# A change to a kernel

A Trainium2 kernel in raw Bass. Each change is traced through the code before it is run; then its result is given, and at the end why.

## The inputs

From the reference program:

~~~python
kernel_name = 'mk_decoder_postln_d1_seqx_r8_88a288'
~~~

The reference program's inputs, by name, type and shape:

~~~text
x: float32 [32, 64, 128]
ctx_1024: float32 [32, 64, 128]
mask_BxS2_fk1: float32 [32, 64]
L0_attn_W_aiv: float32 [128, 3072]
L0_attn_decay_bias: float32 [1024]
L0_attn_W_mix: float32 [1024, 128]
L0_attn_b_mix: float32 [128]
L0_xattn_Wp: float32 [128, 128]
L0_xattn_bp: float32 [128]
L0_ffn_routing_W: float32 [8, 128]
L0_ffn_expert_bias: float32 [8]
L0_ffn_sW1: float32 [128, 64]
L0_ffn_sb1: float32 [64]
L0_ffn_sW2: float32 [64, 128]
L0_ffn_sb2: float32 [128]
L0_ffn_rW1: float32 [8, 128, 64]
L0_ffn_rb1: float32 [8, 64]
L0_ffn_rW2: float32 [8, 64, 128]
L0_ffn_rb2: float32 [8, 128]
~~~

## The kernel

This version passes the check below.

~~~python
import concourse.bass as bass
from concourse import mybir
from contextlib import ExitStack
def decoder_layer(nc, x, ctx_in, mask, w_aiv, decay_bias, w_mix, b_mix, wp, bp, routing_w,
                  expert_bias, s_w1, s_b1, s_w2, s_b2, r_w1, r_b1, r_w2, r_b2, out):
    F32, BF16, U32 = mybir.dt.float32, mybir.dt.bfloat16, mybir.dt.uint32
    ALU, ACT, AXX = mybir.AluOpType, mybir.ActivationFunctionType, mybir.AxisListType.X
    B, S, D = x.shape
    P = 128
    SEQ_T = P // S
    TILES = B * S // P
    TG = 4
    GROUPS = TILES // TG
    TOK = TG * P
    SEQ_G = TG * SEQ_T
    REC = w_mix.shape[0]
    CT = REC // P
    PAD = S + 1
    LEN = SEQ_G * PAD
    NH = 16
    DK = D // NH
    HH = NH // 2
    PAIRS = HH // 2
    UNITS = 2 * TG
    VC = DK + 1
    E, HID = r_b1.shape
    MT = E * HID // P
    EPS, TINY, CLAMP = 1e-5, 1e-10, 1e-4
    GSTART = 1.0 / TINY
    NEG = -1e9
    with ExitStack() as stack:
        def sb(name, shape, dt=F32):
            return stack.enter_context(nc.sbuf_tensor(name, shape, dt))
        def sem(name):
            return stack.enter_context(nc.semaphore(name))
        x_nat = sb("x_nat", [P, TILES, D])
        ctx_nat = sb("ctx_nat", [P, TILES, D])
        ctx_key = sb("ctx_key", [P, B, D])
        waiv_sb = sb("waiv_sb", [P, 3, REC])
        wmix_sb = sb("wmix_sb", [P, CT, D])
        w1_sb = sb("w1_sb", [P, (E + 1) * HID])
        w2_sb = sb("w2_sb", [P, MT + 1, D])
        b2_sb = sb("b2_sb", [E + 1, D])
        wp_nat = sb("wp_nat", [P, D])
        wpT = sb("wpT", [P, D])
        rw_nat = sb("rw_nat", [E, D])
        rwT = sb("rwT", [P, E])
        NV = CT + MT + 1 + TILES
        R_B1, R_MASK = CT, CT + MT + 1
        vec_rows = sb("vec_rows", [NV, P])
        vec = sb("vec", [P, NV])
        mask_rows = sb("mask_rows", [B, SEQ_T, S])
        mask_key = sb("mask_key", [P, B])
        mask_pair = sb("mask_pair", [SEQ_T, TILES, S])
        key_bias = sb("key_bias", [SEQ_T, TILES, S], BF16)
        row_bias = sb("row_bias", [1, 2 * D + E])
        bias_bc = sb("bias_bc", [P, 2 * D + E])
        ones_row = sb("ones_row", [1, P])
        ident = sb("ident", [P, P])
        kmask = sb("kmask", [P, HH])
        sel = sb("sel", [E + 1, MT, P])
        ind = sb("ind", [SEQ_T, P], BF16)
        iota_i = sb("iota_i", [P, TG * E], mybir.dt.int32)
        iota_f = sb("iota_f", [P, TG, E])
        restart = sb("restart", [P, LEN])
        xT = sb("xT", [P, TILES * P])
        cT = sb("cT", [P, TILES, P])
        a_buf = sb("a_buf", [P, CT, LEN])
        q_buf = sb("q_buf", [P, CT, LEN])
        h_buf = sb("h_buf", [P, CT, LEN])
        iv_buf = sb("iv_buf", [P, CT, TOK])
        r1 = sb("r1", [P, TG, D])
        x1 = sb("x1", [P, TG, D])
        x1T = sb("x1T", [P, TOK])
        kexp = [sb(f"kexp{n}", [P, HH, P]) for n in range(2)]
        v2 = [sb(f"v2{n}", [P, SEQ_T, HH, 2 * VC]) for n in range(TG)]
        prob = [sb(f"prob{n}", [P, HH * S]) for n in range(2)]
        probT = [sb(f"probT{n}", [P, HH * S]) for n in range(2)]
        smax = sb("smax", [P, 2, HH])
        mask_q = sb("mask_q", [P, TG])
        rden = sb("rden", [P, 2, NH])
        rdenm = sb("rdenm", [P, 2, NH])
        attn = sb("attn", [P, TG, D])
        attnT = sb("attnT", [P, TOK])
        r2 = sb("r2", [P, TG, D])
        x2 = sb("x2", [P, TG, D])
        x2T = sb("x2T", [P, TOK])
        lg = sb("lg", [P, TG, E])
        top = sb("top", [P, TG, 8])
        top_i = sb("top_i", [P, TG, 8], U32)
        top_f = sb("top_f", [P, TG, 8])
        rt = [sb(f"rt{n}", [P, TG, E]) for n in range(12)]
        cf = sb("cf", [P, TG, E + 1])
        cfT = sb("cfT", [E + 1, TOK])
        hs = sb("hs", [P, MT + 1, TOK])
        hw = ctx_nat[:, :, :].rearrange("p (m t) d -> p m (t d)", m=MT)
        r3 = sb("r3", [P, TG, D])
        y_out = sb("y_out", [P, TG, D])
        norm_sb = {n: (sb(f"st{n}", [P, TG, 6]), sb(f"mv{n}", [P, TG, 2]),
                       sb(f"ln{n}", [P, TG]), sb(f"rstd{n}", [P, TG])) for n in (1, 2, 3)}
        bank = [stack.enter_context(nc.psum_tensor(f"bank{n}", [P, 512], F32)) for n in range(8)]
        ZA, ZI, ZV, MIX, SC0, SC1, TR, PV = bank
        x_in = [sem(f"x_in{g}") for g in range(GROUPS)]
        ctx_in_s = [sem(f"ctx_in{g}") for g in range(GROUPS)]
        key_in = sem("key_in")
        waiv_in = [sem(f"waiv_in{n}") for n in range(4)]
        small_in = sem("small_in")
        w_in = sem("w_in")
        out_done = sem("out_done")
        ident_made = sem("ident_made")
        const_made = sem("const_made")
        pool_step = sem("pool_step")
        dve_const = sem("dve_const")
        prep_tr = sem("prep_tr")
        prep_copied = sem("prep_copied")
        xb_made = sem("xb_made")
        za_ready, zi_ready, zv_ready = sem("za_ready"), sem("zi_ready"), sem("zv_ready")
        a_made, i_made, a2_made, s_made = sem("a_made"), sem("i_made"), sem("a2_made"), sem("s_made")
        a_clamped, iv_made, g_made = sem("a_clamped"), sem("iv_made"), sem("g_made")
        sig_made, u_made, h_made = sem("sig_made"), sem("u_made"), sem("h_made")
        mix_ready = sem("mix_ready")
        res_made = {n: sem(f"res_made{n}") for n in (1, 2, 3)}
        st_made = {n: sem(f"st_made{n}") for n in (1, 2, 3)}
        mv_made = {n: sem(f"mv_made{n}") for n in (1, 2, 3)}
        dev_made = {n: sem(f"dev_made{n}") for n in (1, 2, 3)}
        rstd_made = {n: sem(f"rstd_made{n}") for n in (1, 2, 3)}
        xn_made = {n: sem(f"xn_made{n}") for n in (1, 2, 3)}
        x1T_ready, x1T_made = sem("x1T_ready"), sem("x1T_made")
        kexp_made, v2_made = sem("kexp_made"), sem("v2_made")
        score_ready, max_made, shifted = sem("score_ready"), sem("max_made"), sem("shifted")
        exp_made, pT_ready, pT_made, pv_ready = sem("exp_made"), sem("pT_ready"), sem("pT_made"), sem("pv_ready")
        rden_made, rdenm_made, attn_made = sem("rden_made"), sem("rdenm_made"), sem("attn_made")
        maskq_made = sem("maskq_made")
        attnT_ready, attnT_made, wp_ready = sem("attnT_ready"), sem("attnT_made"), sem("wp_ready")
        x2T_ready, x2T_made = sem("x2T_ready"), sem("x2T_made")
        lg_ready, lg_made = sem("lg_ready"), sem("lg_made")
        top_made, topi_made, topf_made = sem("top_made"), sem("topi_made"), sem("topf_made")
        nabs_made, expl_made, ln1p_made = sem("nabs_made"), sem("expl_made"), sem("ln1p_made")
        route_step = sem("route_step")
        sp_made, act_made, cf_made = sem("sp_made"), sem("act_made"), sem("cf_made")
        cfT_ready, cfT_made = sem("cfT_ready"), sem("cfT_made")
        cb_ready, hid_ready, silu_made, hw_made = sem("cb_ready"), sem("hid_ready"), sem("silu_made"), sem("hw_made")
        y_ready = sem("y_ready")
        w_in_act = sem("w_in_act")
        kb_made = sem("kb_made")
        pick_step = sem("pick_step")
        eps_col = sb("eps_col", [P, 1])
        PREP = ["vec", "mask", "x0", "wp", "rw", "bias"] + [f"x{g}" for g in range(1, GROUPS)] + \
               [f"c{g}" for g in range(GROUPS)]
        prep_at = lambda name: PREP.index(name) + 1
        prep_bank = lambda n: (SC0, SC1, TR, PV)[n % 4]
        PREP_BIAS, PREP_ALL = prep_at("bias"), len(PREP)
        PREP_X = [prep_at(f"x{g}") for g in range(GROUPS)]
        EARLY = prep_at("x0")
        SMALL = 12
        DVE_CONSTS = 8
        ROUTE = 5
        PICK = 6
        seqs = lambda buf, ct: buf[:, ct, :].rearrange("p (s k) -> p s k", k=PAD)[:, :, 1:PAD]
        flat = lambda ap: ap.rearrange("p t d -> p (t d)")
        toks = lambda ap: ap.rearrange("p (s k) -> p s k", k=S)
        tile = lambda ap, t: ap[:, t * P:(t + 1) * P]
        def head_start(engine, *sems):
            for s in sems:
                engine.sem_inc(s, 1)
        def groups(engine, body):
            body(0, None)
            with engine.Fori(1, GROUPS) as i:
                body(i, i - 1)
            body(None, GROUPS - 1)
        block = stack.enter_context(nc.Block())
        @block.sync
        def _(sp):
            sp.sem_inc(out_done, 16)
            tok = lambda a: a.rearrange("(t b) s d -> (b s) t d", b=SEQ_T)
            w3 = w_aiv.rearrange("d (p c) -> d p c", p=3)
            sp.dma_start(x_nat[:, 0:TG, :], tok(x)[:, 0:TG, :]).then_inc(x_in[0], 16)
            for n in range(4):
                cols = slice(n * REC // 4, (n + 1) * REC // 4)
                sp.dma_start(waiv_sb[:, :, cols], w3[:, :, cols]).then_inc(waiv_in[n], 16)
            for g in range(1, GROUPS):
                ts = slice(g * TG, (g + 1) * TG)
                sp.dma_start(x_nat[:, ts, :], tok(x)[:, ts, :]).then_inc(x_in[g], 16)
            for g in range(GROUPS):
                ts = slice(g * TG, (g + 1) * TG)
                sp.dma_start(ctx_nat[:, ts, :], tok(ctx_in)[:, ts, :]).then_inc(ctx_in_s[g], 16)
            for half in range(2):
                sp.dma_start(ctx_key[half * S:(half + 1) * S, :, :],
                             ctx_in.rearrange("b s d -> s b d")).then_inc(key_in, 16)
            sp.dma_start(w1_sb[:, 0:E * HID].rearrange("d (e h) -> d e h", e=E),
                         r_w1.rearrange("e d h -> d e h")).then_inc(w_in, 16)
            sp.dma_start(w1_sb[:, E * HID:], s_w1).then_inc(w_in, 16)
            sp.dma_start(w2_sb[:, 0:MT, :], r_w2.rearrange("(m e) h d -> (e h) m d", e=2)).then_inc(w_in, 16)
            sp.dma_start(w2_sb[0:HID, MT, :], s_w2).then_inc(w_in, 16)
            sp.dma_start(b2_sb[0:E, :], r_b2).then_inc(w_in, 16)
            sp.dma_start(b2_sb[E:E + 1, :], s_b2.rearrange("(a d) -> a d", a=1)).then_inc(w_in, 16)
            out_t = out.rearrange("(t b) s d -> (b s) t d", b=SEQ_T)
            def store(gA, gB):
                if gB is None:
                    return
                sp.wait_ge(xn_made[3], gB * TG + TG + 1)
                sp.dma_start(out_t[:, bass.ds(gB * TG, TG), :], y_out[:, :, :]).then_inc(out_done, 16)
            with sp.Fori(0, GROUPS) as g:
                store(None, g)
            sp.wait_ge(out_done, 16 * GROUPS + 16)
        @block.gpsimd
        def _(pool):
            head_start(pool, v2_made)
            steps = [0]
            def step(ins):
                steps[0] += 1
                ins.then_inc(pool_step, 1)
                pool.wait_ge(pool_step, steps[0])
            step(nc.gpsimd.memset(ident[:, :], 0.0))
            nc.gpsimd.affine_select(out=ident[:, :], in_=ident[:, :], compare_op=ALU.not_equal, fill=1.0, base=0,
                                    pattern=[[-1, P]], channel_multiplier=1).then_inc(ident_made, 1)
            for half in range(2):
                km = kmask[half * S:(half + 1) * S, :]
                step(nc.gpsimd.memset(km, float(DK) ** -0.5))
                step(nc.gpsimd.affine_select(out=km, in_=km, compare_op=ALU.is_ge, fill=0.0, base=0,
                                             pattern=[[-DK, HH]], channel_multiplier=1))
                step(nc.gpsimd.affine_select(out=km, in_=km, compare_op=ALU.is_ge, fill=0.0, base=DK - 1,
                                             pattern=[[DK, HH]], channel_multiplier=-1))
            step(nc.gpsimd.memset(sel[:, :, :], 0.0))
            nc.gpsimd.affine_select(out=sel[:, :, :].rearrange("e m (b h) -> e m b h", b=2),
                                    in_=sel[:, :, :].rearrange("e m (b h) -> e m b h", b=2),
                                    compare_op=ALU.not_equal, fill=1.0, base=0,
                                    pattern=[[-2, MT], [-1, 2], [0, HID]], channel_multiplier=1).then_inc(const_made, 1)
            step(nc.gpsimd.memset(ind[:, :], 0.0))
            nc.gpsimd.affine_select(out=ind[:, :].rearrange("b (c q) -> b c q", c=SEQ_T),
                                    in_=ind[:, :].rearrange("b (c q) -> b c q", c=SEQ_T),
                                    compare_op=ALU.not_equal, fill=1.0, base=0,
                                    pattern=[[-1, SEQ_T], [0, S]], channel_multiplier=1).then_inc(const_made, 1)
            nc.gpsimd.iota(iota_i[:, :], pattern=[[0, TG], [1, E]], base=0, channel_multiplier=0).then_inc(const_made, 1)
            for n in range(TG):
                step(nc.gpsimd.memset(v2[n][:, :, :, :], 0.0))
                step(nc.gpsimd.memset(v2[n][0:S, :, :, DK:VC], 1.0))
                step(nc.gpsimd.memset(v2[n][S:P, :, :, VC + DK:2 * VC], 1.0))
            for g in range(GROUPS):
                pool.wait_ge(prep_copied, PREP_BIAS)
                pool.wait_ge(prep_copied, PREP_X[g])
                xg = x_nat[:, g * TG:(g + 1) * TG, :]
                nc.gpsimd.tensor_tensor(xg, xg, bias_bc[:, None, 0:D].to_broadcast([P, TG, D]),
                                        ALU.add).then_inc(xb_made, 1)
            pool.wait_ge(prep_copied, PREP_ALL)
            pool.wait_ge(key_in, 32)
            with pool.Fori(0, GROUPS) as g:
                for t in range(TG):
                    n = t % 2
                    pool.wait_ge(score_ready, g * UNITS + max(0, 2 * (t - 1)) + 1)
                    pool.wait_ge(v2_made, 2 * (g * TG + t) + 1)
                    nc.gpsimd.tensor_tensor(kexp[n][:, :, :],
                                            cT[:, bass.ds(g * TG + t, 1), :].to_broadcast([P, HH, P]),
                                            kmask[:, :, None].to_broadcast([P, HH, P]), ALU.mult).then_inc(kexp_made, 1)
                    pool.wait_ge(pv_ready, g * UNITS + 1)
                    pool.wait_ge(kexp_made, g * TG + t + 1)
                    for half in range(2):
                        if half:
                            pool.wait_ge(v2_made, 2 * (g * TG + t) + 1 + 1)
                        rows = slice(half * S, (half + 1) * S)
                        seq = bass.ds((g * TG + t) * SEQ_T, SEQ_T)
                        src = ctx_key[rows, seq, :].rearrange("k b (n h d) -> k b n h d", h=2, d=DK)[:, :, :, half, :]
                        nc.gpsimd.tensor_tensor(v2[t][rows, :, :, half * VC:half * VC + DK], src,
                                                mask_key[rows, seq][:, :, None, None].to_broadcast([S, SEQ_T, HH, DK]),
                                                ALU.mult).then_inc(v2_made, 1)
        @block.tensor
        def _(pe):
            def prep(n):
                name, to = PREP[n], prep_bank(n)
                if n >= 4:
                    pe.wait_ge(prep_copied, n - 3)
                if name == "vec":
                    pe.wait_ge(small_in, 16 * SMALL)
                    pe.wait_ge(dve_const, 1)
                    last = nc.tensor.transpose(to[:, 0:NV], vec_rows[:, :], ident[0:NV, 0:NV])
                elif name == "mask":
                    last = nc.tensor.transpose(to[:, 0:B], mask_rows[:, :, :].rearrange("b c s -> b (c s)"), ident[0:B, 0:B])
                elif name == "wp":
                    last = nc.tensor.transpose(to[:, 0:D], wp_nat[:, :], ident[:, :])
                elif name == "rw":
                    last = nc.tensor.transpose(to[:, 0:E], rw_nat[:, :], ident[0:E, 0:E])
                elif name == "bias":
                    pe.wait_ge(dve_const, 2)
                    last = nc.tensor.matmul(to[:, 0:2 * D + E], ones_row[:, :], row_bias[:, :], start=True, stop=True)
                else:
                    src, came = (x_nat, x_in) if name[0] == "x" else (ctx_nat, ctx_in_s)
                    g = int(name[1:])
                    pe.wait_ge(came[g], 16)
                    for t in range(TG):
                        last = nc.tensor.transpose(tile(to, t), src[:, g * TG + t, :], ident[:, :])
                last.then_inc(prep_tr, 1)
            def project(g, ct):
                if isinstance(g, int):
                    pe.wait_ge(waiv_in[ct // 2], 16)
                for p, (z, ready) in enumerate(((ZA, za_ready), (ZI, zi_ready), (ZV, zv_ready))):
                    if not (isinstance(g, int) and ct == 0):
                        pe.wait_ge((a_made, i_made, iv_made)[p], g * CT + ct)
                    if not isinstance(g, int) and ct == 0:
                        if p < 2:
                            pe.wait_ge(hw_made, (g - 1) * MT + 1)
                        else:
                            pe.wait_ge(res_made[3], g - 1 + 1)
                    nc.tensor.matmul(z[:, :], waiv_sb[:, p, ct * P:(ct + 1) * P], xT[:, bass.ds(g * TOK, TOK)],
                                     start=True, stop=True).then_inc(ready, 1)
            def mix(g, ct):
                pe.wait_ge(h_made, g * CT + ct + 1)
                for s in range(SEQ_G):
                    half, t = s % SEQ_T, s // SEQ_T
                    last = nc.tensor.matmul(MIX[half * S:(half + 1) * S, t * D:(t + 1) * D],
                                            h_buf[:, ct, s * PAD + 1:(s + 1) * PAD], wmix_sb[:, ct, :],
                                            start=(ct == 0 and t == 0), stop=(ct == CT - 1), skip_group_check=True)
                if ct == CT - 1:
                    last.then_inc(mix_ready, 1)
            def scores(g, u):
                t, half = divmod(u, 2)
                to = (SC0, SC1)[half]
                if u == 0:
                    pe.wait_ge(x1T_made, g + 1)
                if half == 0:
                    pe.wait_ge(kexp_made, g * TG + t + 1)
                if u >= 2:
                    pe.wait_ge(shifted, g * UNITS + u - 1)
                else:
                    pe.wait_ge(silu_made, g * (MT + 1) + 1)
                pe.nop(nofuse=True)
                nc.tensor.matmul(to[:, :], ind[:, :],
                                 key_bias[:, bass.ds(g * TG + t, 1), :].to_broadcast([SEQ_T, HH, S]),
                                 start=True, stop=False, skip_group_check=True)
                rows = slice(half * S, (half + 1) * S)
                for b in range(SEQ_T):
                    last = nc.tensor.matmul(to[b * S:(b + 1) * S, :], x1T[rows, t * P + b * S:t * P + (b + 1) * S],
                                            kexp[t % 2][rows, :, b * S:(b + 1) * S],
                                            start=False, stop=True, skip_group_check=True)
                last.then_inc(score_ready, 1)
            def turn_probs(g, u):
                pe.wait_ge(exp_made, g * UNITS + u + 1)
                pe.wait_ge(pT_made, g * UNITS + u + 1)
                for p in range(PAIRS):
                    last = nc.tensor.transpose(tile(TR, p), tile(prob[u % 2], p), ident[:, :])
                last.then_inc(pT_ready, 1)
            def values(g, u):
                t, half = divmod(u, 2)
                pe.wait_ge(pT_made, g * UNITS + u + 1 + 1)
                if half == 0:
                    pe.wait_ge(v2_made, 2 * (g * TG + t + 1) + 1)
                    pe.wait_ge(attn_made, g * TG + t + 1)
                for p in range(PAIRS):
                    pair = half * PAIRS + p
                    for b in range(SEQ_T):
                        last = nc.tensor.matmul(PV[b * S:(b + 1) * S, pair * 2 * VC:(pair + 1) * 2 * VC],
                                                probT[u % 2][:, p * P + b * S:p * P + (b + 1) * S],
                                                v2[t][:, b, pair, :], start=True, stop=True)
                last.then_inc(pv_ready, 1)
            def turn(to, src):
                for t in range(TG):
                    last = nc.tensor.transpose(tile(to, t), src[:, t, :], ident[:, :])
                return last
            def turn_attn(g):
                pe.wait_ge(attn_made, g * TG + TG + 1)
                pe.wait_ge(pT_made, g * UNITS + UNITS + 1)
                turn(TR, attn).then_inc(attnT_ready, 1)
            def out_proj(g):
                pe.wait_ge(attnT_made, g + 1)
                pe.wait_ge(shifted, g * UNITS + UNITS)
                for t in range(TG):
                    nc.tensor.matmul(tile(SC0, t), ones_row[:, :], row_bias[:, D:2 * D], start=True, stop=False)
                    last = nc.tensor.matmul(tile(SC0, t), tile(attnT, t), wpT[:, :], start=False, stop=True)
                last.then_inc(wp_ready, 1)
            def turn_x2(g):
                pe.wait_ge(xn_made[2], g * TG + TG + 1)
                turn(SC1, x2).then_inc(x2T_ready, 1)
            def logits(g):
                pe.wait_ge(x2T_made, g + 1)
                for t in range(TG):
                    last = nc.tensor.matmul(TR[:, t * E:(t + 1) * E], tile(x2T, t), rwT[:, :], start=True, stop=True)
                last.then_inc(lg_ready, 1)
            def hidden(g, m):
                width = P if m < MT else HID
                if m == 0:
                    pe.wait_ge(res_made[2], g + 1)
                elif m >= 2:
                    pe.wait_ge(silu_made, g * (MT + 1) + m - 1 + 1)
                nc.tensor.matmul((SC0, SC1)[m % 2][0:width, :], w1_sb[:, m * P:m * P + width], x2T[:, :],
                                 start=True, stop=True).then_inc(hid_ready, 1)
            def turn_cf(g):
                pe.wait_ge(cf_made, g + 1)
                for t in range(TG):
                    last = nc.tensor.transpose(TR[0:E + 1, t * P:(t + 1) * P], cf[:, t, :], ident[:, :])
                last.then_inc(cfT_ready, 1)
            def spread_cf(gA, g, m):
                if m == 0:
                    pe.wait_ge(cfT_made, g + 1)
                if m < 2:
                    if gA is not None:
                        pe.wait_ge((a_made, i_made)[m], gA * CT + CT)
                else:
                    pe.wait_ge(hw_made, g * MT + m - 1 + 1)
                nc.tensor.matmul((ZA, ZI)[m % 2][:, :], sel[:, m, :], cfT[:, :], start=True, stop=True).then_inc(cb_ready, 1)
            def experts_out(gA, g):
                if gA is not None:
                    pe.wait_ge(iv_made, gA * CT + CT)
                pe.wait_ge(silu_made, (g + 1) * (MT + 1) + 1)
                for part in range(MT + 2):
                    if part >= 2:
                        pe.wait_ge(hw_made, g * MT + part)
                    for t in range(TG):
                        if part == 0:
                            lhsT, rhs = tile(cfT, t), b2_sb[:, :]
                        elif part == 1:
                            lhsT, rhs = tile(hs[0:HID, MT, :], t), w2_sb[0:HID, MT, :]
                        else:
                            lhsT, rhs = tile(hw[:, part - 2, :], t), w2_sb[:, part - 2, :]
                        last = nc.tensor.matmul(ZV[:, t * D:(t + 1) * D], lhsT, rhs, start=(part == 0 and t == 0),
                                                stop=(part == MT + 1), skip_group_check=True)
                last.then_inc(y_ready, 1)
            def turn_x1(gA, gB):
                pe.wait_ge(xn_made[1], gA * TG + TG + 1)
                if gB is not None:
                    pe.wait_ge(cfT_made, gB + 1)
                else:
                    pe.wait_ge(prep_copied, PREP_ALL)
                turn(TR, x1).then_inc(x1T_ready, 1)
            def iteration(gA, gB):
                A, Bs = gA is not None, gB is not None
                for q in range(TG):
                    if Bs:
                        if q > 1:
                            values(gB, 2 * q - 3)
                        scores(gB, 2 * q)
                        scores(gB, 2 * q + 1)
                    if A:
                        project(gA, 2 * q)
                    if Bs and q:
                        turn_probs(gB, 2 * q - 2)
                    if A:
                        project(gA, 2 * q + 1)
                    if Bs and q:
                        turn_probs(gB, 2 * q - 1)
                        values(gB, 2 * q - 2)
                    if A and q == TG - 1:
                        mix0(gA)
                        mix(gA, 1)
                if not Bs:
                    for n in range(EARLY, len(PREP)):
                        prep(n)
                    pe.wait_ge(w_in, 16 * 6)
                    pe.wait_ge(const_made, 3)
                    pe.wait_ge(kb_made, 2)
                if Bs:
                    values(gB, UNITS - 3)
                    turn_probs(gB, UNITS - 2)
                    values(gB, UNITS - 2)
                    turn_probs(gB, UNITS - 1)
                if A:
                    mix(gA, 2)
                if Bs:
                    values(gB, UNITS - 1)
                    turn_attn(gB)
                if A:
                    mix(gA, 3)
                if Bs:
                    out_proj(gB)
                if A:
                    mix(gA, 4)
                if Bs:
                    turn_x2(gB)
                if A:
                    mix(gA, 5)
                if Bs:
                    logits(gB)
                    for m in range(MT + 1):
                        hidden(gB, m)
                if A:
                    mix(gA, 6)
                    mix(gA, 7)
                if Bs:
                    turn_cf(gB)
                    for m in range(MT):
                        spread_cf(gA, gB, m)
                    experts_out(gA, gB)
                if A:
                    turn_x1(gA, gB)
            def mix0(g):
                if isinstance(g, int):
                    pe.wait_ge(w_in_act, 16)
                else:
                    pe.wait_ge(res_made[1], g)
                mix(g, 0)
            head_start(pe, score_ready, pT_ready, pv_ready, attnT_ready, x1T_ready)
            pe.wait_ge(ident_made, 1)
            pe.wait_ge(small_in, 16 * SMALL)
            for n in range(EARLY):
                prep(n)
            pe.wait_ge(prep_copied, EARLY)
            groups(pe, iteration)
        @block.scalar
        def _(act):
            head_start(act, silu_made, pT_made, dev_made[1], dev_made[2], dev_made[3])
            row = lambda v: v.rearrange("(a n) -> a n", a=1)
            act.wait_ge(dve_const, 1)
            act.dma_start(vec_rows[0:CT, :], decay_bias.rearrange("(c p) -> c p", p=P)).then_inc(small_in, 16)
            act.dma_start(vec_rows[R_B1:R_B1 + MT, :], r_b1.rearrange("(m e) h -> m (e h)", e=2)).then_inc(small_in, 16)
            act.dma_start(vec_rows[R_B1 + MT:R_B1 + MT + 1, 0:HID], row(s_b1)).then_inc(small_in, 16)
            act.dma_start(vec_rows[R_MASK:NV, :], mask.rearrange("(t b) s -> t (b s)", b=SEQ_T)).then_inc(small_in, 16)
            for c in range(SEQ_T):
                act.dma_start(mask_rows[:, c, :], mask).then_inc(small_in, 16)
            act.dma_start(mask_pair[:, :, :], mask.rearrange("(t b) s -> b t s", b=SEQ_T)).then_inc(small_in, 16)
            act.dma_start(row_bias[:, 0:D], row(b_mix)).then_inc(small_in, 16)
            act.dma_start(row_bias[:, D:2 * D], row(bp)).then_inc(small_in, 16)
            act.dma_start(row_bias[:, 2 * D:], row(expert_bias)).then_inc(small_in, 16)
            act.dma_start(wp_nat[:, :], wp).then_inc(small_in, 16)
            act.dma_start(rw_nat[:, :], routing_w).then_inc(small_in, 16)
            act.dma_start(wmix_sb[:, :, :], w_mix.rearrange("(c p) d -> p c d", p=P)).then_inc(w_in_act, 16)
            def prep_copy(n):
                name, src = PREP[n], prep_bank(n)
                dst = {"vec": vec[:, :], "mask": mask_key[:, :], "wp": wpT[:, :], "rw": rwT[:, :], "bias": bias_bc[:, :]}.get(name)
                if dst is None:
                    g = int(name[1:])
                    dst = xT[:, g * TOK:(g + 1) * TOK] if name[0] == "x" else flat(cT[:, g * TG:(g + 1) * TG, :])
                act.wait_ge(prep_tr, n + 1)
                nc.scalar.activation(dst, src[:, 0:dst.shape[1]], ACT.Copy).then_inc(prep_copied, 1)
            def gates(g, ct):
                first = isinstance(g, int)
                act.wait_ge(za_ready, g * CT + ct + 1)
                if not first:
                    act.wait_ge(h_made, (g - 1) * CT + ct + 1)
                nc.scalar.activation(seqs(a_buf, ct), toks(ZA[:, :]), ACT.Sigmoid, bias=vec[:, ct:ct + 1]).then_inc(a_made, 1)
                act.wait_ge(zi_ready, g * CT + ct + 1)
                if not first:
                    act.wait_ge(sig_made, (g - 1) * CT + ct + 1)
                nc.scalar.activation(iv_buf[:, ct, :], ZI[:, :], ACT.Sigmoid).then_inc(i_made, 1)
            def square(g, ct):
                act.wait_ge(a_clamped, g * CT + ct + 1)
                if not isinstance(g, int):
                    act.wait_ge(h_made, (g - 1) * CT + ct + 1)
                nc.scalar.activation(seqs(q_buf, ct), seqs(a_buf, ct), ACT.Square).then_inc(a2_made, 1)
            def gate_sqrt(g, ct):
                act.wait_ge(a2_made, g * CT + ct + 1)
                nc.scalar.activation(seqs(q_buf, ct), seqs(q_buf, ct), ACT.Sqrt, bias=1.0, scale=-1.0).then_inc(s_made, 1)
            def exps(g, u):
                act.wait_ge(shifted, g * UNITS + u + 1)
                nc.scalar.activation(prob[u % 2][:, :], prob[u % 2][:, :], ACT.Exp).then_inc(exp_made, 1)
            def probs_turned(g, u):
                act.wait_ge(pT_ready, g * UNITS + u + 1 + 1)
                act.wait_ge(pv_ready, g * UNITS + max(0, u - 1) + 1)
                nc.scalar.activation(probT[u % 2][:, :], TR[:, :], ACT.Copy).then_inc(pT_made, 1)
            def deviation(n, g):
                act.wait_ge(mv_made[n], g * TG + TG)
                act.wait_ge(rstd_made[n], g + 1)
                nc.scalar.activation(norm_sb[n][2][:, :], norm_sb[n][1][:, :, 1], ACT.Sqrt,
                                     bias=eps_col[:, :]).then_inc(dev_made[n], 1)
            def iteration(gA, gB):
                A, Bs = gA is not None, gB is not None
                for q in range(TG):
                    if A:
                        gates(gA, 2 * q)
                    if Bs and q:
                        probs_turned(gB, 2 * q - 2)
                    if A:
                        gates(gA, 2 * q + 1)
                        square(gA, 2 * q)
                        square(gA, 2 * q + 1)
                    if Bs and q:
                        probs_turned(gB, 2 * q - 1)
                    if Bs:
                        exps(gB, 2 * q)
                        exps(gB, 2 * q + 1)
                    if A and q == 1:
                        for ct in range(0, 4):
                            gate_sqrt(gA, ct)
                if A and not Bs:
                    for ct in range(4, CT):
                        gate_sqrt(gA, ct)
                    for n in range(EARLY, len(PREP)):
                        prep_copy(n)
                if Bs:
                    probs_turned(gB, UNITS - 2)
                    probs_turned(gB, UNITS - 1)
                    if A:
                        gate_sqrt(gA, 4)
                        gate_sqrt(gA, 5)
                    act.wait_ge(attnT_ready, gB + 2)
                    nc.scalar.activation(attnT[:, :], TR[:, :], ACT.Copy).then_inc(attnT_made, 1)
                    if A:
                        gate_sqrt(gA, 6)
                        gate_sqrt(gA, 7)
                    deviation(2, gB)
                    act.wait_ge(x2T_ready, gB + 1)
                    nc.scalar.activation(x2T[:, :], SC1[:, :], ACT.Copy).then_inc(x2T_made, 1)
                    for m in range(MT + 1):
                        silu(gB, m)
                    nc.scalar.preload_act_table_set("natural_log_exp_and_others")
                    act.wait_ge(nabs_made, gB + 1)
                    nc.scalar.activation(rt[1][:, :, :], rt[0][:, :, :], ACT.Exp).then_inc(expl_made, 1)
                    act.wait_ge(route_step, gB * ROUTE + 1)
                    nc.scalar.activation(rt[3][:, :, :], rt[2][:, :, :], ACT.Ln).then_inc(ln1p_made, 1)
                    act.wait_ge(sp_made, gB + 1)
                    nc.scalar.activation(rt[9][:, :, :], rt[8][:, :, :], ACT.Sqrt).then_inc(act_made, 1)
                    act.wait_ge(cfT_ready, gB + 1)
                    nc.scalar.activation(cfT[:, :], TR[0:E + 1, :], ACT.Copy).then_inc(cfT_made, 1)
                if A:
                    deviation(1, gA)
                    act.wait_ge(x1T_ready, gA + 2)
                    nc.scalar.activation(x1T[:, :], TR[:, :], ACT.Copy).then_inc(x1T_made, 1)
                if Bs:
                    deviation(3, gB)
            def silu(g, m):
                width = P if m < MT else HID
                act.wait_ge(hid_ready, g * (MT + 1) + m + 1)
                nc.scalar.activation(hs[0:width, m, :], (SC0, SC1)[m % 2][0:width, :], ACT.Silu,
                                     bias=vec[0:width, R_B1 + m:R_B1 + m + 1]).then_inc(silu_made, 1)
            for n in range(EARLY):
                prep_copy(n)
            act.wait_ge(prep_copied, EARLY)
            act.wait_ge(dve_const, DVE_CONSTS)
            groups(act, iteration)
        @block.vector
        def _(dve):
            head_start(dve, attn_made, hw_made, res_made[3], rstd_made[1], rstd_made[2], rstd_made[3], xn_made[1], xn_made[2], xn_made[3])
            nc.vector.memset(vec_rows[:, :], 0.0).then_inc(dve_const, 1)
            nc.vector.memset(ones_row[:, :], 1.0).then_inc(dve_const, 1)
            nc.vector.memset(eps_col[:, :], EPS).then_inc(dve_const, 1)
            nc.vector.memset(cf[:, :, E:], 1.0).then_inc(dve_const, 1)
            pads = lambda buf: buf.rearrange("p (s k) -> p s k", k=PAD)[:, :, 0]
            nc.vector.memset(restart[:, :], 0.0).then_inc(dve_const, 1)
            nc.vector.memset(a_buf[:, :, :].rearrange("p c (s k) -> p (c s) k", k=PAD)[:, :, 0], 0.0).then_inc(dve_const, 1)
            nc.vector.memset(q_buf[:, :, :].rearrange("p c (s k) -> p (c s) k", k=PAD)[:, :, 0], 0.0).then_inc(dve_const, 1)
            dve.wait_ge(dve_const, 5)
            nc.vector.memset(pads(restart[:, :]), GSTART).then_inc(dve_const, 1)
            dve.wait_ge(small_in, 16 * SMALL)
            nc.vector.tensor_scalar(key_bias[:, :, :], mask_pair[:, :, :], 0.0, NEG, ALU.is_equal, ALU.mult).then_inc(kb_made, 1)
            dve.wait_ge(const_made, 3)
            nc.vector.tensor_copy(flat(iota_f[:, :, :]), iota_i[:, :]).then_inc(kb_made, 1)
            dve.wait_ge(dve_const, DVE_CONSTS)
            dve.wait_ge(kb_made, 2)
            def scan_decay(g, ct):
                dve.wait_ge(a_made, g * CT + ct + 1)
                nc.vector.tensor_scalar(seqs(a_buf, ct), seqs(a_buf, ct), TINY, 1.0, ALU.max, ALU.min).then_inc(a_clamped, 1)
                dve.wait_ge(i_made, g * CT + ct + 1)
                dve.wait_ge(zv_ready, g * CT + ct + 1)
                nc.vector.tensor_tensor(iv_buf[:, ct, :], ZV[:, :], iv_buf[:, ct, :], ALU.mult).then_inc(iv_made, 1)
                dve.wait_ge(a_clamped, g * CT + ct + 1)
                if not isinstance(g, int) and ct == 0:
                    dve.wait_ge(mix_ready, g)
                nc.vector.tensor_tensor_scan(h_buf[:, ct, :], a_buf[:, ct, :], restart[:, :], 0.0,
                                             ALU.mult, ALU.add).then_inc(g_made, 1)
            def scan_state(g, ct):
                at = g * CT + ct + 1
                dve.wait_ge(s_made, at)
                dve.wait_ge(iv_made, at)
                nc.vector.scalar_tensor_tensor(seqs(q_buf, ct), seqs(q_buf, ct), CLAMP, toks(iv_buf[:, ct, :]),
                                               ALU.max, ALU.mult).then_inc(sig_made, 1)
                dve.wait_ge(sig_made, at)
                dve.wait_ge(g_made, at)
                nc.vector.scalar_tensor_tensor(q_buf[:, ct, :], h_buf[:, ct, :], 1.0, q_buf[:, ct, :],
                                               ALU.min, ALU.mult).then_inc(u_made, 1)
                dve.wait_ge(u_made, at)
                nc.vector.tensor_tensor_scan(h_buf[:, ct, :], a_buf[:, ct, :], q_buf[:, ct, :], 0.0,
                                             ALU.mult, ALU.add).then_inc(h_made, 1)
            def shift(g, u):
                to = (SC0, SC1)[u % 2]
                s3 = lambda a: a.rearrange("p (h k) -> p h k", k=S)
                dve.wait_ge(score_ready, g * UNITS + u + 1 + 1)
                nc.vector.tensor_reduce(smax[:, u % 2, :], s3(to[:, :]), AXX, ALU.max).then_inc(max_made, 1)
                dve.wait_ge(max_made, g * UNITS + u + 1)
                dve.wait_ge(pT_ready, g * UNITS + max(0, u - 1) + 1)
                nc.vector.tensor_tensor(s3(prob[u % 2][:, :]), s3(to[:, :]),
                                        smax[:, u % 2, :].unsqueeze(2).to_broadcast([P, HH, S]),
                                        ALU.subtract).then_inc(shifted, 1)
            def attend(g, t):
                pv = PV[:, 0:NH * VC].rearrange("p (h c) -> p h c", c=VC)
                dve.wait_ge(pv_ready, g * UNITS + 2 * t + 2 + 1)
                nc.vector.reciprocal(rden[:, t % 2, :], pv[:, :, DK]).then_inc(rden_made, 1)
                dve.wait_ge(rden_made, g * TG + t + 1)
                dve.wait_ge(maskq_made, g + 1)
                nc.vector.tensor_scalar(rdenm[:, t % 2, :], rden[:, t % 2, :], mask_q[:, t:t + 1], None,
                                        ALU.mult).then_inc(rdenm_made, 1)
                dve.wait_ge(rdenm_made, g * TG + t + 1)
                if t == 0:
                    dve.wait_ge(attnT_ready, g + 1)
                nc.vector.tensor_tensor(attn[:, t, :].rearrange("p (h c) -> p h c", c=DK), pv[:, :, 0:DK],
                                        rdenm[:, t % 2, :].unsqueeze(2).to_broadcast([P, NH, DK]),
                                        ALU.mult).then_inc(attn_made, 1)
            def stats(n, g, r):
                st, mv, ln, rs = norm_sb[n]
                dve.wait_ge(res_made[n], g + (2 if n == 3 else 1))
                for t in range(TG):
                    nc.vector.bn_stats(st[:, t, :], r[:, t, :]).then_inc(st_made[n], 1)
                dve.wait_ge(dev_made[n], g + 1)
                for t in range(TG):
                    dve.wait_ge(st_made[n], g * TG + t + 1)
                    dve.nop(nofuse=True)
                    nc.vector.bn_aggr(mv[:, t, :], st[:, t, :]).then_inc(mv_made[n], 1)
            def normalise(n, g, r, xn):
                st, mv, ln, rs = norm_sb[n]
                dve.wait_ge(dev_made[n], g + 2)
                nc.vector.reciprocal(rs[:, :], ln[:, :]).then_inc(rstd_made[n], 1)
                dve.wait_ge(rstd_made[n], g + 2)
                for t in range(TG):
                    nc.vector.tensor_scalar(xn[:, t, :], r[:, t, :], mv[:, t, 0:1], rs[:, t:t + 1],
                                            ALU.subtract, ALU.mult).then_inc(xn_made[n], 1)
            def residual1(g):
                dve.wait_ge(mix_ready, g + 1)
                dve.wait_ge(xb_made, g + 1)
                nc.vector.tensor_tensor(flat(r1[:, :, :]), MIX[:, :],
                                        x_nat[:, bass.ds(g * TG, TG), :].rearrange("p t d -> p (t d)"),
                                        ALU.add).then_inc(res_made[1], 1)
                stats(1, g, r1)
            def norm1(gA):
                dve.wait_ge(x1T_ready, gA + 1)
                normalise(1, gA, r1, x1)
            def residual2(g):
                dve.wait_ge(wp_ready, g + 1)
                for t in range(TG):
                    last = nc.vector.scalar_tensor_tensor(r2[:, t, :], tile(SC0, t), mask_q[:, t:t + 1], x1[:, t, :],
                                                          ALU.mult, ALU.add)
                last.then_inc(res_made[2], 1)
                stats(2, g, r2)
            def route_logits(g):
                dve.wait_ge(lg_ready, g + 1)
                nc.vector.tensor_tensor(lg[:, :, :], TR[:, 0:TG * E].rearrange("p (t e) -> p t e", e=E),
                                        bias_bc[:, None, 2 * D:].to_broadcast([P, TG, E]), ALU.add).then_inc(lg_made, 1)
                dve.wait_ge(lg_made, g + 1)
                nc.vector.scalar_tensor_tensor(rt[0][:, :, :], lg[:, :, :], -1.0, lg[:, :, :], ALU.mult, ALU.min).then_inc(nabs_made, 1)
                for t in range(TG):
                    nc.vector.max(top[:, t, :], lg[:, t, :]).then_inc(top_made, 1)
                for t in range(TG):
                    dve.wait_ge(top_made, g * TG + t + 1)
                    dve.nop(nofuse=True)
                    nc.vector.max_index(top_i[:, t, :], top[:, t, :], lg[:, t, :]).then_inc(topi_made, 1)
                dve.wait_ge(topi_made, g * TG + TG)
                nc.vector.tensor_copy(top_f[:, :, :], top_i[:, :, :]).then_inc(topf_made, 1)
            def route_combine(g):
                step = lambda n: dve.wait_ge(route_step, g * ROUTE + n)
                e, u, dlt, dg, rc = rt[1], rt[2], rt[4], rt[5], rt[6]
                dve.wait_ge(expl_made, g + 1)
                nc.vector.tensor_scalar(u[:, :, :], e[:, :, :], 1.0, None, ALU.add).then_inc(route_step, 1)
                step(1)
                nc.vector.tensor_scalar(dlt[:, :, :], u[:, :, :], 1.0, None, ALU.subtract).then_inc(route_step, 1)
                nc.vector.tensor_scalar(rt[11][:, :, :], u[:, :, :], 1.0, None, ALU.is_equal).then_inc(route_step, 1)
                step(2)
                nc.vector.tensor_scalar(dg[:, :, :], dlt[:, :, :], 1e-30, None, ALU.max).then_inc(route_step, 1)
                step(4)
                nc.vector.reciprocal(rc[:, :, :], dg[:, :, :]).then_inc(route_step, 1)
                dve.wait_ge(topf_made, g + 1)
                pick = lambda n: top_f[:, :, n:n + 1].to_broadcast([P, TG, E])
                nc.vector.tensor_tensor(rt[10][:, :, :], iota_f[:, :, :], pick(0), ALU.is_equal).then_inc(pick_step, 1)
                nc.vector.tensor_tensor(rt[7][:, :, :], iota_f[:, :, :], pick(1), ALU.is_equal).then_inc(pick_step, 1)
                dve.wait_ge(pick_step, g * PICK + 2)
                nc.vector.tensor_tensor(rt[10][:, :, :], rt[10][:, :, :], rt[7][:, :, :], ALU.add).then_inc(pick_step, 1)
                dve.wait_ge(ln1p_made, g + 1)
                step(5)
                nc.vector.tensor_tensor(rt[3][:, :, :], rt[3][:, :, :], rc[:, :, :], ALU.mult).then_inc(pick_step, 1)
                dve.wait_ge(pick_step, g * PICK + 4)
                nc.vector.tensor_tensor(rt[3][:, :, :], rt[3][:, :, :], rt[11][:, :, :], ALU.add).then_inc(pick_step, 1)
                dve.wait_ge(pick_step, g * PICK + 5)
                nc.vector.tensor_tensor(rt[3][:, :, :], rt[3][:, :, :], e[:, :, :], ALU.mult).then_inc(pick_step, 1)
                dve.wait_ge(pick_step, g * PICK + 6)
                nc.vector.scalar_tensor_tensor(rt[8][:, :, :], lg[:, :, :], 0.0, rt[3][:, :, :], ALU.max, ALU.add).then_inc(sp_made, 1)
                dve.wait_ge(act_made, g + 1)
                nc.vector.tensor_tensor(cf[:, :, 0:E], rt[9][:, :, :], rt[10][:, :, :], ALU.mult).then_inc(cf_made, 1)
            def weigh(g, m):
                dve.wait_ge(cb_ready, g * MT + m + 1)
                dve.wait_ge(silu_made, g * (MT + 1) + m + 1 + 1)
                nc.vector.tensor_tensor(hw[:, m, :], (ZA, ZI)[m % 2][:, :], hs[:, m, :], ALU.mult).then_inc(hw_made, 1)
            def residual3(g):
                dve.wait_ge(y_ready, g + 1)
                nc.vector.tensor_tensor(flat(r3[:, :, :]), ZV[:, :], flat(x2[:, :, :]), ALU.add).then_inc(res_made[3], 1)
                stats(3, g, r3)
            def norm3(g):
                dve.wait_ge(out_done, 16 * g + 16)
                normalise(3, g, r3, y_out)
            def iteration(gA, gB):
                A, Bs = gA is not None, gB is not None
                if Bs:
                    dve.wait_ge(prep_copied, PREP_ALL)
                    nc.vector.tensor_copy(mask_q[:, :], vec[:, bass.ds(R_MASK + gB * TG, TG)]).then_inc(maskq_made, 1)
                for q in range(TG):
                    for ct in (2 * q, 2 * q + 1):
                        if A:
                            scan_decay(gA, ct)
                        if Bs:
                            shift(gB, ct)
                        if A and q >= 2:
                            scan_state(gA, ct - 4)
                    if Bs and q >= 2:
                        attend(gB, q - 2)
                if Bs:
                    attend(gB, 2)
                    attend(gB, 3)
                if A:
                    scan_state(gA, 4)
                if Bs:
                    residual2(gB)
                if A:
                    scan_state(gA, 5)
                if Bs:
                    normalise(2, gB, r2, x2)
                if A:
                    scan_state(gA, 6)
                if Bs:
                    route_logits(gB)
                if A:
                    scan_state(gA, 7)
                if A:
                    residual1(gA)
                if Bs:
                    route_combine(gB)
                    for m in range(MT):
                        weigh(gB, m)
                if A:
                    norm1(gA)
                if Bs:
                    residual3(gB)
                    norm3(gB)
            groups(dve, iteration)
_INS = ['x', 'ctx_1024', 'mask_BxS2_fk1', 'L0_attn_W_aiv', 'L0_attn_decay_bias', 'L0_attn_W_mix',
        'L0_attn_b_mix', 'L0_xattn_Wp', 'L0_xattn_bp', 'L0_ffn_routing_W', 'L0_ffn_expert_bias',
        'L0_ffn_sW1', 'L0_ffn_sb1', 'L0_ffn_sW2', 'L0_ffn_sb2', 'L0_ffn_rW1', 'L0_ffn_rb1',
        'L0_ffn_rW2', 'L0_ffn_rb2']
_OUTS = [((32, 64, 128), 'float32')]
def kernel(**inputs):
    import numpy as _np
    import concourse.bacc as _bacc
    from concourse import mybir as _mybir
    from concourse.bass_utils import run_bass_kernel_spmd as _run
    nc = _bacc.Bacc("TRN2", target_bir_lowering=False, num_devices=1)
    arrays, args = {}, []
    for name in _INS:
        a = _np.ascontiguousarray(inputs[name])
        arrays[f"in_{name}_dram"] = a
        args.append(nc.dram_tensor(f"in_{name}_dram", a.shape, _mybir.dt.from_np(a.dtype), kind="ExternalInput").ap())
    for i, (shape, dtype) in enumerate(_OUTS):
        dt = _mybir.dt.from_np(_np.dtype(dtype))
        args.append(nc.dram_tensor(f"out_{i}_dram", shape, dt, kind="ExternalOutput").ap())
    decoder_layer(nc, *args)
    r = _run(nc, [arrays], core_ids=[0])
    return r.results[0]["out_0_dram"]
~~~

## The check

Each version is built for the chip and then run in the instruction-level simulator with its race detector on. The run must end, and the outputs must be finite and agree with the reference within bounds. A version can fail by a data race, a semaphore race, a deadlock, NaN or inf, wrong values, a read of memory that it has not written, or a refusal by the build. The simulator fills memory that was never written with NaN and refuses most reads of bytes that still belong to an earlier tile.

## Change 1, to the kernel above

~~~diff
--- before.py
+++ after.py
@@ -558,13 +558,14 @@
                         probs_turned(gB, 2 * q - 2)
                     if A:
                         gates(gA, 2 * q + 1)
-                        square(gA, 2 * q)
-                        square(gA, 2 * q + 1)
                     if Bs and q:
                         probs_turned(gB, 2 * q - 1)
                     if Bs:
                         exps(gB, 2 * q)
                         exps(gB, 2 * q + 1)
+                    if A:
+                        square(gA, 2 * q)
+                        square(gA, 2 * q + 1)
                     if A and q == 1:
                         for ct in range(0, 4):
                             gate_sqrt(gA, ct)
@@ -633,12 +634,13 @@
             nc.vector.tensor_copy(flat(iota_f[:, :, :]), iota_i[:, :]).then_inc(kb_made, 1)
             dve.wait_ge(dve_const, DVE_CONSTS)
             dve.wait_ge(kb_made, 2)
-            def scan_decay(g, ct):
+            def clamp_gate(g, ct):
                 dve.wait_ge(a_made, g * CT + ct + 1)
                 nc.vector.tensor_scalar(seqs(a_buf, ct), seqs(a_buf, ct), TINY, 1.0, ALU.max, ALU.min).then_inc(a_clamped, 1)
                 dve.wait_ge(i_made, g * CT + ct + 1)
                 dve.wait_ge(zv_ready, g * CT + ct + 1)
                 nc.vector.tensor_tensor(iv_buf[:, ct, :], ZV[:, :], iv_buf[:, ct, :], ALU.mult).then_inc(iv_made, 1)
+            def scan_decay(g, ct):
                 dve.wait_ge(a_clamped, g * CT + ct + 1)
                 if not isinstance(g, int) and ct == 0:
                     dve.wait_ge(mix_ready, g)
@@ -776,15 +778,20 @@
                     dve.wait_ge(prep_copied, PREP_ALL)
                     nc.vector.tensor_copy(mask_q[:, :], vec[:, bass.ds(R_MASK + gB * TG, TG)]).then_inc(maskq_made, 1)
                 for q in range(TG):
-                    for ct in (2 * q, 2 * q + 1):
-                        if A:
-                            scan_decay(gA, ct)
-                        if Bs:
-                            shift(gB, ct)
-                        if A and q >= 2:
-                            scan_state(gA, ct - 4)
+                    if Bs:
+                        shift(gB, 2 * q)
+                        shift(gB, 2 * q + 1)
+                    if A:
+                        clamp_gate(gA, 2 * q)
+                        clamp_gate(gA, 2 * q + 1)
                     if Bs and q >= 2:
                         attend(gB, q - 2)
+                    if A:
+                        scan_decay(gA, 2 * q)
+                        scan_decay(gA, 2 * q + 1)
+                    if A and q >= 2:
+                        scan_state(gA, 2 * q - 4)
+                        scan_state(gA, 2 * q - 3)
                 if Bs:
                     attend(gB, 2)
                     attend(gB, 3)
~~~

### Trace

1. The diff, hunk by hunk.
 - Scalar `iteration`: `square(gA, 2q)` and `square(gA, 2q+1)` move from before `probs_turned(gB, 2q-1)` to after both `exps`. Touched: `a_buf`, `q_buf`, `a_clamped`, `h_made`, `a2_made`.
 - Vector: `scan_decay` is split. `clamp_gate` keeps the clamp and the `ZV * iv_buf` product (`a_clamped`, `iv_made`). `scan_decay` keeps the `h_buf` scan (`g_made`).
 - Vector `iteration`: per q the order becomes shift 2q, shift 2q+1, clamp_gate 2q, clamp_gate 2q+1, attend q-2, scan_decay twice, scan_state twice. Before, the two ct values were interleaved, each `scan_decay` ahead of its `shift`.

2. Constants: B=32, S=64, so TILES=16, TG=4, GROUPS=4, CT=8 (`project` runs to 2q+1=7, mix to 7), UNITS=8. `groups` runs `body(0, None)`, then `(i, i-1)` for i=1..3, then `body(None, 3)`.

3. Does the moved square lose an order? It still waits `a_clamped >= g*CT+ct+1` and, past the first group, `h_made >= (g-1)*CT+ct+1`, so the clamp's write and the old state scan's read of `q_buf` are both covered. `gate_sqrt` for 0..3 stands at q==1, after square(3) in issue order, and waits `a2_made >= g*CT+ct+1`. Gates of the next group wait `h_made`, and that scan follows `s_made`, hence the square. Data order holds.

4. Does the split `scan_decay` lose an order? It waits `a_clamped` at its own ct, and `mix_ready >= g` at ct 0 past the first group. The `i_made` and `zv_ready` waits go with the product that needs them. `scan_state` waits `s_made`, `iv_made`, `g_made` itself. No wait was dropped.

5. First body, gA=0, gB=None. Vector q=0: clamp_gate(0) needs `a_made>=1`, `i_made>=1`, `zv_ready>=1`. PE project(0) needs only inputs. It then reaches project(1), which wants `a_made>=1`, `i_made>=1`, `iv_made>=1`; clamp_gate(0) gives the last. clamp_gate(1) follows, then two decay scans. Scalar's gates(1) comes before its squares, so `za_ready>=2` needs nothing from the squares. At q=2 scan_state(0) wants `s_made>=1`, issued at Scalar's q==1. At q=3 PE's mix0 wants `h_made>=1`, which scan_state(0) raises. No shift exists here, so this body finishes, with `iv_made`=8.

6. Loop trip i=1: gA=1, gB=0, q=0. Vector starts with shift(0): `score_ready >= 2`, from head start 1 plus scores(0). PE issues scores(0) and scores(1) before project(8-based ct 0), needing `silu_made>=1`, which is the head start, plus `x1T_made` and `kexp_made`. Then `pT_ready >= 1`, the head start. shift(1) wants `score_ready>=3` and `pT_ready >= 0+0+1`. Both pass. clamp_gate(0) and (1) follow: PE project(0) wants `res_made[3] >= 1` (head start) and `hw_made>=1`; project(1) wants `iv_made>=9`, raised by clamp_gate(0). Afterwards `iv_made`=10. Scalar does gates(0), gates(1), exps(0), exps(1), then squares. Trip q=0 ends.

7. Same body, q=1. The PE queue reads: scores(2), scores(3), project(2), turn_probs(0), project(3), turn_probs(1), values(0).
 - scores(2) wants `shifted >= 0+2-1` = 1, scores(3) wants 2; both were raised at q=0.
 - project(2) wants `a_made`, `i_made`, `iv_made >= 8+2` = 10. All met.
 - turn_probs(0) wants `exp_made>=1` and `pT_made>=1`. Met; `pT_ready` becomes 2.

8. Is the moved shift pair compatible with project(3)? Vector's q=1 queue now begins shift(2), shift(3), clamp_gate(2), clamp_gate(3).
 - shift(2): `dve.wait_ge(pT_ready, g * UNITS + max(0, u - 1) + 1)` gives 0+1+1 = 2. Met by turn_probs(0).
 - shift(3): the same line gives 0+2+1 = 3. The values come from head start 1, turn_probs(0) to 2, turn_probs(1) to 3. So shift(3) needs turn_probs(1).
 - turn_probs(1) sits behind project(3) on PE. For p=2, project(3) waits `(a_made, i_made, iv_made)[p], g * CT + ct`, that is `iv_made >= 8+3` = 11.
 - `iv_made` stands at 10. The eleventh increment is clamp_gate(2)'s product, which stands after shift(3) on Vector.

9. Can anything else break that ring? `iv_made` has no head start and is incremented only in `clamp_gate`. `pT_ready` is raised only by its head start and by `turn_probs`. Each engine's waits are taken in program order, so Vector cannot reach clamp_gate(2) past shift(3)'s wait, and PE cannot reach turn_probs(1) past project(3)'s wait. The Trainium skill's PSUM page lets the tensor queue pull only weight loads ahead, with matmuls in program order, so no reordering helps. The cycle is PE project(3) → clamp_gate(2) → shift(3) → turn_probs(1) → PE project(3).

10. In the old order the queue was decay(2) with its product, shift(2), decay(3), shift(3). `iv_made` reached 11 before shift(3) waited, and project(3) could run. The order, not a count, is what closes the ring.

11. Remaining engines. Scalar at q=1 passes gates(2), probs_turned(0), then gates(3). `za_ready` and `zi_ready` for ct 3 are raised because project(3) blocks only at p=2, so gates(3) completes. probs_turned(1) then wants `pT_ready>=3` and stalls too, before the moved squares. The moved squares play no part in the ring.

12. Weighing: steps 3 to 6 show no race or wrong byte before the stall. The ring of step 8 holds on every schedule, in the first trip of the loop at q=1. The forecast is a deadlock between the tensor and vector engines, with Scalar and Pool stalled behind them.

Verdict before the run: it deadlocks (chance of passing: 2 in 100).

### Result

The version deadlocked.

~~~text
DeadlockException: Deadlock detected!
simulate(): machine quiescent with 10 timeline(s) still parked — deadlock:
  Core 0: DVE waits for PE, PE waits for DVE.
  The program has branches, so an instruction said to be still to come may never run.
  Core 0: DVE is stuck at I-1973 (TensorTensor, kernel.py:669): pT_ready (Sem163) is 2 and must be >= 3. PE I-651 (Matmult, kernel.py:339) adds 1 on each pass of its loop, and PE is stuck in that loop at I-659; 15 more instructions would add to it.
  Core 0: PE is stuck at I-659 (Matmult, kernel.py:303): iv_made (Sem131) is 10 and must be >= 11. DVE I-1947 (TensorTensor, kernel.py:642) adds 1 on each pass of its loop, and DVE is stuck in that loop at I-1973; 7 more instructions would add to it.
  Core 0: SP is stuck at I-2556 (FusedRegOps, just before kernel.py:202): xn_made3 (Sem154) is 1 and must be >= 5. DVE I-2345 (TensorScalarPtr, kernel.py:702) would add 1, but comes 215 instructions after I-1973, where DVE is stuck; 7 more instructions would add to it.
  Core 0: ACT is stuck at I-1492 (EventSemaphore, just before kernel.py:546): pT_ready (Sem163) is 2 and must be >= 3. PE I-651 (Matmult, kernel.py:339) adds 1 on each pass of its loop, and PE is stuck in that loop at I-659; 15 more instructions would add to it.
  Core 0: PL is stuck at I-2558 (FusedRegOps, just before kernel.py:252): score_ready (Sem159) is 5 and must be >= 9. PE I-582 (Matmult, kernel.py:331) adds 1 on each pass of its loop, a
~~~

## Trying a fix

Step 8 found this fault. The message's `pT_ready` 2 against 3 is `shift(3)`'s wait before line 669, and `iv_made` 10 against 11 is `project(3)`'s at line 303. A repair must issue `clamp_gate(2q)` before `shift(2q+1)`. Swapping the two pairs supplies that and keeps both pairs.

~~~diff
--- before.py
+++ after.py
@@ -779,10 +779,10 @@
                     nc.vector.tensor_copy(mask_q[:, :], vec[:, bass.ds(R_MASK + gB * TG, TG)]).then_inc(maskq_made, 1)
                 for q in range(TG):
+                    if A:
+                        clamp_gate(gA, 2 * q)
+                        clamp_gate(gA, 2 * q + 1)
                     if Bs:
                         shift(gB, 2 * q)
                         shift(gB, 2 * q + 1)
-                    if A:
-                        clamp_gate(gA, 2 * q)
-                        clamp_gate(gA, 2 * q + 1)
                     if Bs and q >= 2:
                         attend(gB, q - 2)
~~~

Both clamps of a pair now need only `project(2q)`, `project(2q+1)` and the gates. On PE these stand behind `turn_probs(2q-2)`, whose exponentials come from the previous q. `iv_made` reaches 11, so `turn_probs(1)` can release `shift(3)`. The new risk is a ring through `attend` or the late squares, but `attend(q-2)` needs only `values(2q-3)`, at the start of PE's q. No count changes, so a pass is likely. Chance of passing: 93 in 100.

The patched version passed the check.

The run confirms in the simulator (not run on a chip) that the swap cures the fault. It gives up only the place of the shifts ahead of the clamps. "A repair must issue" is false: moving `turn_probs(gB, 2 * q - 1)` ahead of `project(gA, 2 * q + 1)` would also open the ring (not run). "these stand behind" is false of `project(2q)`, issued before `turn_probs(2q-2)`. "needs only" is false: `attend` also waits for `maskq_made` and, at t=0, `attnT_ready`.

## Why change 1 failed

The deciding rule comes from the code: an engine's stream must not place a wait ahead of its own increment when the producer that would satisfy the wait needs that increment first. Before the change, the product stood inside `scan_decay`, ahead of the shift of the same ct, and that placement protected these lines.

A chip would hang too (not run). The Trainium skill's PSUM page gives Vector a strict FIFO queue and lets TensorE pull only weight loads ahead of matmuls kept in program order, and its hang page lists unsatisfiable semaphore waits as a cause.

The trace in hindsight. Step 8 decided it, and the message prints the counts that it set out. Step 9 closed the ring by finding no other increment that could open it, and step 10 found why the old interleaving escaped. Step 11 is confirmed as well: the message shows ACT stalled where that step put it, before the moved squares. The patched version keeps the moved squares and the split `scan_decay`, which settles in the simulator the questions of steps 3 and 4.

To carry over. When a change regroups two interleaved pipelines on one engine, take each wait that moved ahead of an increment and follow the semaphore's producer back through its own queue. If a wait there needs an increment that now stands behind the moved wait, the engines deadlock even though no wait was dropped and every count is right.
